# A change to a kernel

A Trainium2 kernel in raw Bass. Each change is traced through the code before it is run; then its result is given, and at the end why.

## The inputs

From the reference program:

~~~python
kernel_name = 'mk_adaln_attn_ffn_d1_seqx_r4_e9f8de'
~~~

The reference program's inputs, by name, type and shape:

~~~text
x: float32 [4, 512, 512]
cond_2048: float32 [4, 512]
L0_cond_coupling: float32 [512, 512]
L0_cond_bias: float32 [512]
L0_attn_Wqkv_w: float32 [1536, 512]
L0_attn_Wqkv_b: float32 [1536]
L0_cond2_ada_w: float32 [512, 3072]
L0_cond2_ada_b: float32 [3072]
L0_cond2_qkv_w: float32 [512, 6144]
L0_cond2_qkv_b: float32 [6144]
L0_cond2_out_w: float32 [2048, 512]
L0_cond2_out_b: float32 [512]
L0_cond2_ffn_w1: float32 [512, 2048]
L0_cond2_ffn_b1: float32 [2048]
L0_cond2_ffn_w2: float32 [2048, 512]
L0_cond2_ffn_b2: float32 [512]
L0_ffn_up_weight: float32 [2048, 512]
L0_ffn_down_weight: float32 [512, 2048]
L0_ffn_up_scale: float32 [2048]
L0_ffn_down_scale: float32 [512]
L0_ffn_output_scale: float32 [1]
~~~

## The kernel

This version passes the check below. Parts that the changes do not touch are left out, as marked.

~~~python
from contextlib import ExitStack
import numpy as np
import concourse.bass as bass
from concourse import mybir
F32 = mybir.dt.float32
F32R = mybir.dt.float32r
F16 = mybir.dt.float16
BF16 = mybir.dt.bfloat16
ALU = mybir.AluOpType
ACT = mybir.ActivationFunctionType
AX = mybir.AxisListType
P = 128
B, T, D = 4, 512, 512
C = D // P
TOK = B * T
TT = T // P
# ... lines 17 to 23 left out
SCALE = 8192.0
# ... lines 25 to 28 left out
    def __init__(self, sem, start=0):
        self.sem, self.now = sem, start
# ... lines 31 to 35 left out
TURN_AT, CHUNK, GROUPS_FROM, GROUPS0 = 8, 64, 4, 12
CHUNKS = T // CHUNK
H0, DH0 = 16, 32
STATE_SCALE, TURN_SCALE = 64.0, 256.0
PRODUCTS = ((0, 0), (0, 1), (1, 0))
KEY_SCALE = float(1.0 / np.sqrt(D // 16))
def scan_phase(nc, io, x_dram, u_dram, swapped_dram, v_dram, held):
    sems = []
    with ExitStack() as ctx:
        def sb(n, s, d): return ctx.enter_context(nc.sbuf_tensor(n, s, d))
        def ps(n): return ctx.enter_context(nc.psum_tensor(n, [P, 512], F32))
        def sem(n):
            sems.append(nc.alloc_semaphore(n))
            return sems[-1]
        xT = sb("xT", [P, C, B, T], F32)
        drive = sb("drive", [P, C, B, T], F32)
# ... lines 52 to 60 left out
        bias_s = sb("bias_s", [P, C], F32)
# ... lines 62 to 70 left out
        net = sb("net", [P, C, B], F32)
        cub = sb("cub", [P, C, B], F32)
        slope = sb("slope", [P, C, B], F32)
        known = sb("known", [P, STAGES, C, B], F32)
        twice = sb("twice", [P, C, B], F32)
        thirds = sb("thirds", [P, STAGES - 1, C, B], F32)
        mix = sb("mix", [P, C, B, 3], F32)
        gq = sb("gq", [P, 2, C, B], F32)
        gp = sb("gp", [P, 4, C, B], F32)
        drive_now = sb("drive_now", [P, C, B], F32)
        factors = sb("factors", [P, 5, C, B], F32)
        p_sum = sb("p_sum", [P, C, B], F32)
        banks = [ps(f"bank{i}") for i in range(4)]
        ada_bank, fill_bank = ps("ada_bank"), ps("fill_bank")
        turn_bank = [fill_bank, ps("turn_bank")]
        wq = wT[:, :, :, :].rearrange("p i c d -> p (i c d)").bitcast(F16).rearrange("p (a c n) -> p a c n", a=2, c=C)
        less_identity = sb("less_identity", [P, P], F16)
        states = sb("states", [P, 2, 2, C, B, CHUNK], F16)
        state = sb("state", [P, 2, C, B], F32)
        u_out = sb("u_out", [P, 2 * C, B * CHUNK], F32)
        v_out = sb("v_out", [P, 2, H0, DH0 + 1], F32)
        qk_bias = sb("qk_bias", [P, 2 * C], F32)
        ada = held["ada"]
        ada_bias = sb("ada_bias", [P, ADA], F32)
# ... lines 95 to 100 stand in the diff
        s_th = sem("s_th")
        s_tf = sem("s_tf")
        s_tl = sem("s_tl")
        s_mm = sem("s_mm")
        s_rate = sem("s_rate")
        s_net, s_third, s_psum, s_p = sem("s_net"), sem("s_third"), sem("s_psum"), sem("s_p")
        s_dve, s_pool = sem("s_dve"), sem("s_pool")
        s_now, s_factors, s_v_ones = sem("s_now"), sem("s_factors"), sem("s_v_ones")
        s_kept = sem("s_kept")
        s_table = sem("s_table")
        s_x_out, s_ada_bias, s_ada, s_ada_done = sem("s_x_out"), sem("s_ada_bias"), sem("s_ada"), sem("s_ada_done")
        s_ada_w = [sem(f"s_ada_w{i}") for i in range(ADA_SLOTS)]
        s_wq = [sem(f"s_wq{i}") for i in range(4)]
        s_qk_bias, s_key, s_turned, s_free, s_whi, s_rest = [sem("s_" + n) for n in ("qk_bias", "key", "turned", "free", "whi", "rest")]
        s_split, s_group, s_u, s_less, s_held = [sem("s_" + n) for n in ("split", "group", "u_out", "less", "held")]
        block = ctx.enter_context(nc.Block())
        x_tiles = io["x"].rearrange("b (i r p) d -> (b i) p r d", p=P, r=2)
        PAIRS = B * TT // 2
        WT = 3 * D // P
        UNSCALE = 1.0 / (STATE_SCALE * TURN_SCALE)
        FREE_TURNS = 2 * WT
        STORES = 9 * C + 4
        def chunk_of(t):
            c, at = t // CHUNK, t % CHUNK - GROUPS_FROM
            return c, at // 4 if c >= 1 and 0 <= at < 4 * GROUPS0 else None, at % 4
        def store_swapped(queue, c, g, parts):
            of = u_out[:, 2 * g:2 * g + 2, :].rearrange("p e (b t) -> p (e b) t", b=B)
            for i in parts:
                to = 16 * (i ^ 1)
                queue.dma_start(swapped_dram[to:to + 16, 2 * g * B:(2 * g + 2) * B, c * CHUNK:(c + 1) * CHUNK],
                                of[16 * i:16 * i + 16]).then_inc(s_u, 16)
        @block.sync
        def _(sp):
            sp.dma_start(coup[:, :, :], io["L0_cond_coupling"].rearrange("(c p) k -> p c k", p=P)).then_inc(s_coup, 16)
            for j in range(PAIRS):
# ... lines 136 to 142 stand in the diff
                if m >= 4:
                    sp.wait_ge(s_turned, m - 3)
                sp.dma_start(rows[:, m % 4, :], w_tiles[m]).then_inc(s_wq[m % 4], 16)
            sp.wait_ge(s_tr, C + 2 * PAIRS)
            for m in range(4):
                load_weights(m)
            with nc.allow_non_contiguous_dma(reason="bias values, once"):
                sp.dma_start(qk_bias[:, :], io["L0_attn_Wqkv_b"][0:2 * D].rearrange("(m p) -> p m", p=P)).then_inc(s_qk_bias, 16)
                sp.dma_start(ada_bias[:, :], io["L0_cond2_ada_b"].rearrange("(m p) -> p m", p=P)).then_inc(s_ada_bias, 16)
            ada_w_view = io["L0_cond2_ada_w"].rearrange("(c p) n -> p c n", p=P)
            def load_ada(e):
                if e >= ADA_SLOTS:
# ... lines 155 to 161 stand in the diff
                load_weights(m)
            for e in range(ADA_SLOTS, ADA // ADA_PER):
                load_ada(e)
            def store_qk(c, g):
                of = u_out[:, 2 * g:2 * g + 2, :].rearrange("p e (b t) -> p (e b) t", b=B)
                sp.dma_start(u_dram[:, 2 * g * B:(2 * g + 2) * B, c * CHUNK:(c + 1) * CHUNK], of).then_inc(s_u, 16)
            sp.wait_ge(s_v_ones, 1)
            def store_v(c, pair):
                for b in range(2):
                    sp.dma_start(v_dram[2 * pair + b, c * CHUNK:(c + 1) * CHUNK, :], v_out[CHUNK * b:CHUNK * b + CHUNK, pair].rearrange("p h n -> p (h n)")).then_inc(s_u, 16)
            for c in range(CHUNKS - 1):
                sp.wait_ge(s_free, FREE_TURNS + GROUPS0 * (c + 1))
                for g in range(C):
                    store_qk(c, g)
                    store_swapped(sp, c, g, range(8))
                for pair in range(2):
                    store_v(c, pair)
                if c == 0:
                    sp.wait_ge(s_ada_done, ADA)
                    sp.dma_start(held["bias_rows"][0:48, :], io["L0_cond2_qkv_b"].rearrange("(m p) -> m p", p=P)).then_inc(s_held, 16)
                    sp.dma_start(held["bias_rows"][48:52, :], io["L0_cond2_out_b"].rearrange("(m p) -> m p", p=P)).then_inc(s_held, 16)
                    sp.dma_start(held["bias_rows"][52:56, :], io["L0_cond2_ffn_b2"].rearrange("(m p) -> m p", p=P)).then_inc(s_held, 16)
                    qkv_w = io["L0_cond2_qkv_w"].rearrange("(c p) n -> p c n", p=P)
                    for x in range(2):
                        sp.dma_start(held["raw_qk"][:, x], qkv_w[:, :, x * INNER:x * INNER + DH1]).then_inc(s_held, 16)
                    sp.dma_start(held["raw_vo"], qkv_w[:, :, 2 * INNER:2 * INNER + 512]).then_inc(s_held, 16)
                    with nc.allow_non_contiguous_dma(reason="2048 bias values, once"):
# ... lines 189 to 192 left out
                    sp.dma_start(held["sin"], io["const_sin"]).then_inc(s_held, 16)
                    sp.dma_start(held["x"], x_dram[:, :, 0, :]).then_inc(s_held, 16)
                    with nc.allow_non_contiguous_dma(reason="512 bias values, once"):
                        sp.dma_start(held["v_bias"], io["L0_attn_Wqkv_b"][2 * D:3 * D].rearrange("(m p) -> p m", p=P)).then_inc(s_held, 16)
            done = FREE_TURNS + GROUPS0 * (CHUNKS - 1)
            for g in range(C):
                sp.wait_ge(s_free, done + 2 * g + 2)
                store_qk(CHUNKS - 1, g)
                store_swapped(sp, CHUNKS - 1, g, range(4))
            for pair in range(2):
                sp.wait_ge(s_free, done + 2 * C + 2 * pair + 2)
                store_v(CHUNKS - 1, pair)
            sp.wait_ge(s_held, 16 * 13)
            sp.wait_ge(s_u, 16 * STORES * CHUNKS)
        @block.scalar
        def _(act):
            act.dma_start(identity[:, :], io["const_identity"]).then_inc(s_small, 16)
            act.dma_start(cond_rows[:, :], io["cond_2048"]).then_inc(s_small, 16)
            with nc.allow_non_contiguous_dma(reason="512 bias values, once"):
                act.dma_start(bias_c[:, :], io["L0_cond_bias"].rearrange("(c p) -> p c", p=P)).then_inc(s_small, 16)
            act.wait_ge(s_small, 48)
            act.activation(less_identity[:, :], identity[:, :], ACT.Copy, scale=-1.0 / TURN_SCALE).then_inc(s_less, 1)
            act.wait_ge(s_pre, 1)
            act.activation(scratch[:, 4:8], scratch[:, 0:4], ACT.Tanh).then_inc(s_table, 1)
# ... lines 217 to 227 stand in the diff
                    act.wait_ge(s_group, GROUPS0 * (c - 1))
                act.wait_ge(s_clip, t + 1)
                act.activation(states[:, c % 2, 0, :, :, at], q[:, :, :], ACT.Copy, scale=STATE_SCALE / SCALE)
                if t >= 3:
                    act.wait_ge(s_split, t - 2)
                act.activation(state[:, t % 2], q[:, :, :], ACT.Copy, scale=STATE_SCALE / SCALE).then_inc(s_kept, 1)
            def one_step(t, behind=None):
                for s in range(STAGES):
                    u = s % 2
                    for half, at in enumerate(HALVES):
                        act.wait_ge(s_q, t * 2 * STAGES + (2 * s + half + 1))
                        act.activation(tanh_parts[:, u, at, :, 0], ys[:, s, at, :, 2], ACT.Tanh, scale=1.0 / SCALE).then_inc(s_th, 1)
                        act.activation(tanh_full[:, u, at], ys[:, s, at, :, 2], ACT.Tanh, scale=1.0 / SCALE).then_inc(s_tf, 1)
                    if s == 0 and t >= 1:
                        keep(t)
                    if behind is not None:
                        behind(s)
            def ada_block(m):
                act.activation(ada[:, m, :], ada_bank[:, m * B:(m + 1) * B], ACT.Identity, bias=ada_bias[:, m:m + 1]).then_inc(s_ada_done, 1)
            def turned_part(m, half, part):
                if part == 0:
                    act.wait_ge(s_turned, m + 1)
                else:
                    act.wait_ge(s_rest, m + 1)
                of = turn_bank[m % 2][:, half * 2 * P:(half + 1) * 2 * P].rearrange("p (c n) -> p c n", c=2)
                act.activation(wq[:, part, 2 * half:2 * half + 2, m * P:(m + 1) * P], of, ACT.Copy,
                               scale=TURN_SCALE).then_inc(s_whi if part == 0 else s_free, 1)
            def take_qk(m, bank):
                act.activation(u_out[:, m % C * 2 + m // C, :], bank[:, 0:B * CHUNK], ACT.Identity, bias=qk_bias[:, m:m + 1],
                               scale=UNSCALE if m < C else UNSCALE * KEY_SCALE).then_inc(s_free, 1)
            def take_v(pair, n, bank):
                heads = slice(n * H0 // 2, (n + 1) * H0 // 2)
                act.activation(v_out[:, pair, heads, 0:DH0], bank[:, 0:2 * P].rearrange("p (h n) -> p h n", n=DH0), ACT.Copy,
                               scale=UNSCALE).then_inc(s_free, 1)
            def take(c, g):
                act.wait_ge(s_group, GROUPS0 * (c - 1) + g + 1)
                if g == 0 and c >= 2:
                    act.wait_ge(s_u, 16 * STORES * (c - 1))
                if g < 2 * C:
                    take_qk(g, fill_bank)
                else:
                    take_v((g - 2 * C) // 2, g % 2, fill_bank)
            act.wait_ge(s_w, 2)
            for t in range(T):
                m, part = (t - TURN_AT - 1) // 2, (t - TURN_AT - 1) % 2
                first = (t - ADA_AT - ADA) * 2
# ... lines 274 to 280 stand in the diff
                else:
                    one_step(t)
                if t == TURN_AT + 2 * WT + 1:
                    act.wait_ge(s_qk_bias, 16)
                    act.activation(qk_bias[:, C:2 * C], qk_bias[:, C:2 * C], ACT.Copy, scale=KEY_SCALE).then_inc(s_key, 1)
                    act.wait_ge(s_key, 1)
                c, g, at = chunk_of(t)
                if g is not None and at == 3:
                    take(c, g)
            keep(T)
            done = GROUPS0 * (CHUNKS - 1)
            act.wait_ge(s_u, 16 * STORES * (CHUNKS - 1))
            for j in range(GROUPS0):
                act.wait_ge(s_group, done + j + 1)
                if j < 2 * C:
                    take_qk(j // 2 + j % 2 * C, banks[j % 4])
                else:
                    take_v((j - 2 * C) // 2, j % 2, banks[j % 4])
                if j % 2 == 1 and 0 <= j // 2 - 1 < C:
                    act.wait_ge(s_free, FREE_TURNS + done + j - 1)
                    store_swapped(act, CHUNKS - 1, j // 2 - 1, range(4, 8))
        @block.tensor
        def _(pe):
            pe.wait_ge(s_small, 48)
            pe.wait_ge(s_coup, 16)
            for k in range(C):
                for m in range(C):
                    last = pe.matmul(banks[k][:, m * P:(m + 1) * P], coup[:, m, k * P:(k + 1) * P], identity[:, :],
                                     is_transpose=True, start=(m == 0), stop=(m == C - 1), skip_group_check=True)
                last.then_inc(s_tr, 1)
# ... lines 311 to 322 stand in the diff
            last.then_inc(s_tr, 1)
            pe.wait_ge(s_w, 3)
            pe.wait_ge(s_ones, 1)
            def ada_part(m, k):
                e = m // ADA_PER
                if m % ADA_PER == 0 and k == 0:
                    pe.wait_ge(s_ada_w[e % ADA_SLOTS], 16 * (e // ADA_SLOTS + 1))
                at = m % ADA_PER * P
                last = pe.matmul(ada_bank[:, m * B:(m + 1) * B], ada_w[e % ADA_SLOTS][:, k, at:at + P], condT[:, k, :],
                                 start=(m == 0 and k == 0), stop=(m == ADA - 1 and k == C - 1), skip_group_check=True)
                if k == C - 1:
                    last.then_inc(s_ada, 1)
            def turn(m, c):
                if c == 0:
                    pe.wait_ge(s_wq[m % 4], 16 * (m // 4 + 1))
                    if m >= 2:
                        pe.wait_ge(s_free, 2 * (m - 1))
                last = pe.matmul(turn_bank[m % 2][:, c * P:(c + 1) * P], rows[:, m % 4, c * P:(c + 1) * P], identity[:, :],
                                 start=(c == 0), stop=False, skip_group_check=True)
                if c == C - 1:
                    last.then_inc(s_turned, 1)
            def less_high(m):
                pe.wait_ge(s_whi, 2 * m + 2)
                pe.matmul(turn_bank[m % 2][:, :].rearrange("p (c n) -> p c n", c=C), less_identity[:, :], wq[:, 0, :, m * P:(m + 1) * P],
                          start=False, stop=True, skip_group_check=True).then_inc(s_rest, 1)
            def qk_product(c, x, bank, m):
                k, (a, b) = x // 3, PRODUCTS[x % 3]
                return pe.matmul(bank[:, 0:B * CHUNK], wq[:, a, k, m], states[:, c % 2, b, k].rearrange("p b t -> p (b t)"),
# ... lines 351 to 365 left out
            def one_step(t, behind=None):
                for s in range(STAGES):
                    u, w_of = s % 2, WEIGHTS_OF[s]
                    out = banks[2 * u:2 * u + 2]
                    def low_blocks(outputs, inputs):
                        for m in outputs:
                            sums = out[m // 2][:, (m % 2) * 3 * B:(m % 2 + 1) * 3 * B].rearrange("p (b n) -> p b n", n=3)
                            for k in inputs:
                                pe.matmul(sums[:, :, 2], w_lo[:, w_of, k, m * P:(m + 1) * P], tanh_parts[:, u, k, :, 0],
                                          start=(m % 2 == 0 and k == 0), stop=False, skip_group_check=True)
                    def high_blocks(outputs, inputs):
                        for m in outputs:
                            sums = out[m // 2][:, (m % 2) * 3 * B:(m % 2 + 1) * 3 * B].rearrange("p (b n) -> p b n", n=3)
                            for k in inputs:
                                last = pe.matmul(sums[:, :, 1:3], w_hi[:, w_of, k, m * P:(m + 1) * P], tanh_parts[:, u, k],
                                                 start=False, stop=(m % 2 == 1 and k == C - 1), skip_group_check=True)
                        return last
                    pe.wait_ge(s_th, t * 2 * STAGES + (2 * s + 1))
                    low_blocks((0, 1, 2, 3), (0, 1))
                    pe.wait_ge(s_th, t * 2 * STAGES + (2 * s + 2))
                    low_blocks((0, 1, 2, 3), (2, 3))
                    pe.wait_ge(s_tl, t * 2 * STAGES + (2 * s + 1))
                    high_blocks((0, 1), (0, 1))
                    pe.wait_ge(s_tl, t * 2 * STAGES + (2 * s + 2))
                    high_blocks((0, 1), (2, 3)).then_inc(s_mm, 1)
                    high_blocks((2, 3), (0, 1, 2, 3)).then_inc(s_mm, 1)
                    if behind is not None:
                        behind(s)
            def plain(first, count):
                with pe.Fori(0, count // PE_UNROLL) as steps:
                    for i in range(PE_UNROLL):
                        one_step(steps * PE_UNROLL + (i + first))
            plain(0, TURN_AT)
            for t in range(TURN_AT, ADA_AT):
                m, odd = (t - TURN_AT) // 2, (t - TURN_AT) % 2
                if odd:
                    one_step(t, lambda s: less_high(m) if s == STAGES - 1 else None)
                else:
                    one_step(t, lambda s: turn(m, s))
            for m in range(ADA):
                one_step(ADA_AT + m, lambda s: ada_part(m, s))
            plain(ADA_AT + ADA, CHUNK - ADA_AT - ADA)
            pe.wait_ge(s_free, FREE_TURNS)
            for c in range(1, CHUNKS):
                at, free = c * CHUNK, FREE_TURNS + GROUPS0 * (c - 1)
                plain(at, GROUPS_FROM)
                at += GROUPS_FROM
                pe.wait_ge(s_split, c * CHUNK)
                with pe.Fori(0, 2 * C) as m:
                    for i in range(4):
                        one_step(m * 4 + (at + i), behind(i, lambda x: qk_product(c - 1, x, fill_bank, bass.ds(m * P, P)), m + free))
                at, free = at + 8 * C, free + 2 * C
                for pair in range(2):
                    with pe.Fori(0, 2) as n:
                        for i in range(4):
                            one_step(n * 4 + (at + i),
                                     behind(i, lambda x: v_product(c - 1, x, fill_bank, pair, bass.ds(n * (2 * P) + 2 * D, 2 * P)), n + free))
                    at, free = at + 8, free + 2
                plain(at, (c + 1) * CHUNK - at)
            pe.wait_ge(s_q, T * 2 * STAGES + 2)
            for j in range(GROUPS0):
                if j >= 4:
                    pe.wait_ge(s_free, FREE_TURNS + GROUPS0 * (CHUNKS - 1) + j - 3)
                if j == 0:
                    pe.wait_ge(s_split, T)
                for x in range(12):
                    if j < 2 * C:
                        m = j // 2 + j % 2 * C
                        last = qk_product(CHUNKS - 1, x, banks[j % 4], slice(m * P, (m + 1) * P))
                    else:
                        at = 2 * D + j % 2 * 2 * P
                        last = v_product(CHUNKS - 1, x, banks[j % 4], (j - 2 * C) // 2, slice(at, at + 2 * P))
                last.then_inc(s_group, 1)
        @block.vector
        def _(v):
            v.memset(scratch[:, 0:4], 0.0).then_inc(s_pre, 1)
            v.wait_ge(s_small, 48)
            v.tensor_scalar(bias_s[:, :], bias_c[:, :], SHIFT_P, SCALE, ALU.subtract, ALU.mult).then_inc(s_bias, 1)
            for k in range(C):
                v.wait_ge(s_tr, k + 1)
                for i, gain in enumerate((H, 2 * H, H / 3)):
                    v.tensor_scalar(wT[:, i, k, :], banks[k][:, :], gain * SCALE, None, ALU.mult).then_inc(s_ev, 1)
            v.wait_ge(s_ev, 3 * C)
# ... lines 449 to 458 stand in the diff
            v.wait_ge(s_w, 3)
# ... lines 460 to 465 stand in the diff
            v.tensor_scalar(ys[:, 0, :, :, 2], condT[:, :, :], SCALE, None, ALU.mult).then_inc(s_q, 2)
            v.wait_ge(s_q, 2)
            v.wait_ge(s_ones, 1)
            n = 0
            marks = {}
            def own(name, ins):
                nonlocal n
                ins.then_inc(s_dve, 1)
                n += 1
                marks[name] = n
            def after(name):
                if name in marks:
                    v.wait_ge(s_dve, marks[name])
            def stt(out, in0, scalar, in1, op0=ALU.mult, op1=ALU.add):
                return v.scalar_tensor_tensor(out=out, in0=in0, scalar=scalar, in1=in1, op0=op0, op1=op1)
            def low_part(t, s, half):
                u, at = s % 2, HALVES[half]
                v.wait_ge(s_tf, t * 2 * STAGES + (2 * s + half + 1))
                v.tensor_tensor(tanh_parts[:, u, at, :, 1], tanh_full[:, u, at], tanh_parts[:, u, at, :, 0],
                                ALU.subtract).then_inc(s_tl, 1)
            def result(t, s, between=None):
                u, to = s % 2, (s + 1) % STAGES
                for half, at in enumerate(HALVES):
                    v.wait_ge(s_mm, t * 2 * STAGES + (2 * s + half + 1))
                    if half == 0 and s != 2:
                        after("base")
                    v.tensor_tensor_scan(ys[:, to, at].rearrange("p c b n -> p (c b n)"), mix[:, at].rearrange("p c b n -> p (c b n)"),
                                         banks[2 * u + half][:, 0:C // 2 * B * 3], 0.0, ALU.mult, ALU.add).then_inc(s_q, 1)
                    if half == 0 and between is not None:
                        between()
            def cubed(y, gain=1.0):
                own("cub", stt(cub[:, :, :], y, -gain / (3.0 * SCALE * SCALE), y, ALU.mult, ALU.mult))
# ... lines 498 to 503 left out
            def stage_0(t):
                v.wait_ge(s_q, t * 2 * STAGES + 2)
                v.tensor_scalar(q[:, :, :], ys[:, 0, :, :, 2], -CLAMP * SCALE, CLAMP * SCALE, ALU.max, ALU.min).then_inc(s_clip, 1)
# ... lines 507 to 555 left out
            def stage_3(t):
# ... lines 557 to 560 left out
                low_part(t, 3, 1)
                sloped(y3, THIRD + GAIN[3])
                v.wait_ge(s_psum, t + 1)
                own("moved", stt(p_new[:, :, :], rate[:, 3], EPSILON * H / 3, p_sum[:, :, :]))
                after("slope")
                own("base", v.tensor_tensor(mix[:, :, :, 1], slope[:, :, :], known[:, 3], ALU.add))
                after("moved")
                v.tensor_scalar(p[:, :, :], p_new[:, :, :], (-CLAMP - SHIFT_P) * SCALE, (CLAMP - SHIFT_P) * SCALE,
                                ALU.max, ALU.min).then_inc(s_p, 1)
                result(t, 3)
            for t in range(T):
                stage_0(t)
                stage_1(t)
                stage_2(t)
                stage_3(t)
            v.wait_ge(s_q, T * 2 * STAGES + 2)
            v.tensor_scalar(q[:, :, :], ys[:, 0, :, :, 2], -CLAMP * SCALE, CLAMP * SCALE, ALU.max, ALU.min).then_inc(s_clip, 1)
        @block.gpsimd
        def _(g):
            f = EPSILON * H / 3
            values = [1 - 4 * THIRD, H / 3, f, 2 * f]
            by_rest, by_third_h, by_f, by_two_f = [factors[:, i] for i in range(len(values))]
            for i, value in enumerate(values):
                last = g.memset(factors[:, i], value)
# ... lines 585 to 591 stand in the diff
            def own(ins):
                nonlocal n
                ins.then_inc(s_pool, 1)
                n += 1
                return n
            def after(mark):
                g.wait_ge(s_pool, mark)
            def state_low(t, of, c, at):
                g.wait_ge(s_kept, t)
                high, low = [states[:, c % 2, part, :, :, bass.ds(at, 1)].rearrange("p c b o -> p c (b o)") for part in (0, 1)]
                tt(low, state[:, of], high, ALU.subtract).then_inc(s_split, 1)
            def one_step(t, low=None):
                g.tensor_copy(drive_now[:, :, :], drive[:, :, :, bass.ds(t, 1)].rearrange("p c b o -> p c (b o)")).then_inc(s_now, 1)
                g.wait_ge(s_now, t + 1)
                g.wait_ge(s_p, t + 1)
                tt(net[:, :, :], drive_now[:, :, :], p[:, :, :], ALU.subtract).then_inc(s_net, 1)
                g.wait_ge(s_clip, t + 1)
                g.wait_ge(s_rate, t * 3 + 1)
                own(tt(gq[:, 0], q[:, :, :], by_rest, ALU.mult))
                g.wait_ge(s_net, t + 1)
                of_net = own(tt(gq[:, 1], net[:, :, :], by_third_h, ALU.mult))
                if low is not None:
                    state_low(t, *low)
                after(of_net)
                tt(thirds[:, 0], gq[:, 0], gq[:, 1], ALU.add).then_inc(s_third, 1)
                g.wait_ge(s_rate, t * 3 + 2)
                own(tt(gp[:, 0], rate[:, 0], by_f, ALU.mult))
                g.wait_ge(s_rate, t * 3 + 3)
                both = own(tt(gp[:, 1], rate[:, 1], rate[:, 2], ALU.add))
                after(both)
                both = own(tt(gp[:, 2], gp[:, 1], by_two_f, ALU.mult))
                after(both)
                both = own(tt(gp[:, 3], gp[:, 2], gp[:, 0], ALU.add))
                after(both)
                tt(p_sum[:, :, :], gp[:, 3], p[:, :, :], ALU.add).then_inc(s_psum, 1)
            def settle():
                nonlocal n
                g.sem_clear(s_pool)
# ... lines 630 to 635 stand in the diff
                with g.Fori(0, CHUNK // UNROLL - 1) as steps:
                    settle()
                    for i in range(UNROLL):
                        one_step(steps * UNROLL + (c * CHUNK + UNROLL + i), (i % 2, c, steps * UNROLL + (UNROLL + i - 1)))
            state_low(T, T % 2, CHUNKS - 1, CHUNK - 1)
    nc.clear_and_free_semaphores(sems)
    nc.all_engine_barrier()
PARTS = (0, 1)
def product(pe, out, weight, activation, chunks):
    n = 0
    for k in range(chunks):
        for a, b in PRODUCTS:
            last = pe.matmul(out, weight(a, k), activation(b, k), start=(n == 0), stop=(n == 3 * chunks - 1))
            n += 1
    return last
M0 = D // P
NEG_INF = -10000.0
ROUND_TILES = ((0, 1), (2,), (3,))
ROUND_BLOCKS = [[(i, j) for i in tiles for j in range(i + 1)] for tiles in ROUND_TILES]
ROUNDS = B * M0 * 3
class Tile:
    def __init__(self, n):
        self.n, self.row, self.g, self.of_k = n, n // (2 * M0), n // 2 % M0, n % 2 == 1
        self.m = M0 + self.g if self.of_k else self.g
# ... lines 660 to 671 left out
def causal_phase(nc, io, x_dram, u_dram, swapped_dram, v_dram, xa_dram, held):
    sems = []
    with ExitStack() as ctx:
        def sb(n, s, d=F32): return ctx.enter_context(nc.sbuf_tensor(n, s, d))
        def sem(n):
            sems.append(nc.alloc_semaphore(n))
            return sems[-1]
        def ps(n): return ctx.enter_context(nc.psum_tensor(n, [P, 512], F32))
# ... lines 680 to 688 left out
        val = sb("val", [P, 2, TT, H0, DH0 + 1])
# ... lines 690 to 695 left out
        tokens = sb("o_tokens", [P, TT, D])
# ... lines 697 to 794 left out
        def _(pe):
# ... lines 796 to 836 left out
            def turn_back(row, c):
# ... lines 838 to 841 left out
                for i in range(TT):
                    last = pe.matmul(turn_bank[use % 2][:, i * P:(i + 1) * P], tokens[:, i, c * P:(c + 1) * P], identity[:, :],
                                     is_transpose=True, start=(i == 0), stop=(i == TT - 1), skip_group_check=True)
# ... lines 845 to 862 left out
        def _(act):
            def rotated_high(t):
# ... lines 865 to 867 left out
                act.activation(qk[0][:, t.m, :], turned[:, :], ACT.Copy).then_inc(s_rhi, 1)
            def exps(k, j):
# ... lines 870 to 872 left out
                for n, (at, wide) in enumerate(pieces(k)):
                    last = act.activation(probs[:, k % 2, j, at:at + wide], score_bank[j][:, at:at + wide], ACT.Exp, bias=shift[:, j, n:n + 1])
                last.then_inc(s_exped, 1)
            def copied(k, j):
# ... lines 877 to 879 left out
                act.activation(pt[:, k % 2, j, 0:width(k)], turn_bank[use_of[k, j] % 2][:, 0:width(k)], ACT.Copy).then_inc(s_freed_act, 1)
# ... lines 881 to 954 left out
TILES_V = TT
# ... lines 956 to 959 left out
class Plan:
    def __init__(self):
# ... lines 962 to 965 left out
        for u in range(HEADS):
# ... lines 967 to 973 left out
            elif g >= 1:
# ... lines 975 to 988 left out
        last = len(self.norms) - 1
# ... lines 990 to 1003 left out
def attention_phase(nc, io, xa_dram, n1_dram, n2_dram, base_dram, held):
    sems = []
    plan = Plan()
    with ExitStack() as ctx:
        def sb(n, s, d=F32): return ctx.enter_context(nc.sbuf_tensor("t_" + n, s, d))
        def ps(n): return ctx.enter_context(nc.psum_tensor("t_" + n, [P, 512], F32))
        def sem(n):
            sems.append(nc.alloc_semaphore("t_" + n))
            return sems[-1]
        score_bank, turn_bank = [ps(f"scores{i}") for i in range(2)], [ps(f"turned{i}") for i in range(2)]
        out_bank, bank = ps("out"), [ps(f"bank{i}") for i in range(3)]
# ... lines 1015 to 1017 left out
        bias = sb("bias", [P, 56])
# ... lines 1019 to 1024 left out
        val = [sb(f"v{p}", [P, 2, TT, GROUP * DH1], F32R) for p in PARTS]
        att = [sb(f"a{p}", [P, 2, GROUP, T], F32R) for p in PARTS]
        pt = [sb(f"pt{p}", [P, TT, TT, P], F32R) for p in PARTS]
        peak, shift, sums, inverse = [sb(n, [P, TT]) for n in ("peak", "shift", "sums", "inverse")]
# ... lines 1029 to 1031 left out
        s_bturn, s_bias, s_own = sem("bturn"), sem("bias"), sem("own")
# ... lines 1033 to 1153 left out
        def _(pe):
            def free(unit):
# ... lines 1156 to 1160 left out
                elif before.kind == "mean":
                    pe.wait_ge(s_cent, C * before.a + C)
                elif before.kind == "var":
# ... lines 1164 to 1174 left out
            def project(unit):
# ... lines 1176 to 1189 left out
                elif unit.kind == "v":
# ... lines 1191 to 1209 left out
            def scores(u, i):
# ... lines 1211 to 1214 left out
                elif i == 0:
# ... lines 1216 to 1219 left out
            def turn(u, i):
# ... lines 1221 to 1223 left out
                for j in range(TT):
                    last = pe.matmul(turn_bank[i % 2][:, j * P:(j + 1) * P], probs[:, i, j * P:(j + 1) * P], identity[:, :], is_transpose=True,
                                     start=(j == 0), stop=(j == TT - 1), skip_group_check=True)
                last.then_inc(s_turned, 1)
            def values(u):
# ... lines 1229 to 1232 left out
                if h == 0:
                    pe.wait_ge(s_ulo, plan.place["v", group, TT - 1].i + 1)
                n = 0
                for j in range(TT):
                    for a, b in PRODUCTS:
                        last = pe.matmul(out_bank[:, :], val[a][:, group % 2, j, h * DH1:(h + 1) * DH1], pt[b][:, :, j, :],
                                         start=(n == 0), stop=(n == 3 * TT - 1))
# ... lines 1240 to 1266 left out
            for i in range(TT):
# ... lines 1268 to 1272 left out
        def _(act):
            def weights_high(h):
                for x in range(2):
# ... lines 1276 to 1278 left out
                    act.activation(w_qk[0][:, x], raw_qk[:, x], ACT.Copy).then_inc(s_qkhi, 1)
            def weights_vo_high(w):
# ... lines 1281 to 1284 left out
                act.activation(w_vo[0][:, :, :], raw_vo[:, :, :], ACT.Copy).then_inc(s_vohi, 1)
            def take(unit):
                act.wait_ge(s_proj, unit.n + 1)
                of = bank[unit.n % 3]
                if unit.kind == "v":
                    if unit.a >= 2:
                        act.wait_ge(s_valued, GROUP * (unit.a - 1))
                    act.activation(val[0][:, unit.a % 2, unit.b, :], of[:, :], ACT.Copy).then_inc(s_uhi, 1)
# ... lines 1293 to 1296 left out
                act.activation((q_p, k_p)[x][0][:, :], of[:, :], ACT.Identity, bias=bias[:, x * H1 + unit.a % H1:x * H1 + unit.a % H1 + 1]).then_inc(s_uhi, 1)
            def high(u, i):
# ... lines 1299 to 1301 left out
                act.activation(pt[0][:, i], turn_bank[i % 2][:, :].rearrange("p (j t) -> p j t", j=TT), ACT.Copy).then_inc(s_high, 1)
            def exp(u, i):
# ... lines 1304 to 1306 left out
                act.activation(probs[:, i, :], score_bank[i % 2][:, :], ACT.Exp, bias=shift[:, i:i + 1], scale=SCORE_SCALE,
                               accum_out=sums[:, i:i + 1]).then_inc(s_exped, 1)
            def att_high(u):
# ... lines 1310 to 1313 left out
                act.activation(att[0][:, group % 2, h, :], out_bank[:, :], ACT.Identity,
                               bias=bias[:, 2 * H1 + u % H1:2 * H1 + u % H1 + 1]).then_inc(s_ahi, 1)
            def norm_high(j, c):
# ... lines 1317 to 1319 left out
                elif kind == 2:
# ... lines 1321 to 1323 left out
                act.activation(parts[0][:, c, :], norm_source(j)[:, c, :], ACT.Copy).then_inc(s_nxhi, 1)
# ... lines 1325 to 1327 left out
            def norm_square_high(j, c):
                act.wait_ge(s_nsq, C * j + c + 1)
                act.wait_ge(s_cent, C * j + C)
                act.activation(parts[0][:, c, :], src[:, c, :], ACT.Copy).then_inc(s_nqhi, 1)
# ... lines 1332 to 1334 left out
            def norm_out_high(j, c):
# ... lines 1336 to 1338 left out
                act.activation(norm_out(j)[0][:, c, :], centred[:, c, :], ACT.Identity, bias=ada[:, at, row:row + 1]).then_inc(s_nohi, 1)
            def norm_base(j, c):
# ... lines 1341 to 1343 left out
                act.activation(carried[row % 2][:, c, :], carried[row % 2][:, c, :], ACT.Identity, bias=gated[:, 1, c, row:row + 1]).then_inc(s_ncar, 1)
            def start_row(row):
                act.wait_ge(s_car[row % 2], 16 * (row // 2 + 1))
                for c in range(C):
                    act.activation(carried[row % 2][:, c, :], carried[row % 2][:, c, :], ACT.Identity, bias=gated[:, 0, c, row:row + 1]).then_inc(s_start, 1)
# ... lines 1349 to 1407 left out
            for i in range(TT):
# ... lines 1409 to 1421 left out
        def _(v):
# ... lines 1423 to 1428 left out
            def take(unit):
# ... lines 1430 to 1447 left out
                v.scalar_tensor_tensor(out=lo, in0=of[:, :], scalar=bias[:, at:at + 1], in1=hi.bitcast(F32), op0=ALU.add,
# ... lines 1449 to 1456 left out
            def low(u, i):
                v.wait_ge(s_high, 4 * u + i + 1)
                v.tensor_tensor(pt[1][:, i], turn_bank[i % 2][:, :].rearrange("p (j t) -> p j t", j=TT), pt[0][:, i].bitcast(F32),
# ... lines 1460 to 1466 left out
            def att_low(u):
                group, h = u // GROUP, u % GROUP
                v.wait_ge(s_ahi, u + 1)
                v.scalar_tensor_tensor(out=att[1][:, group % 2, h, :], in0=out_bank[:, :], scalar=bias[:, 2 * H1 + u % H1:2 * H1 + u % H1 + 1],
# ... lines 1471 to 1513 left out
            v.tensor_copy(bias[:, :], score_bank[0][:, 0:56]).then_inc(s_bias, 1)
            v.wait_ge(s_bias, 1)
            for kind in (1, 2):
                at = SCALES[kind]
                v.tensor_scalar(one_plus[:, kind - 1], ada[:, at:at + C, :], 1.0, None, ALU.add)
                for b in range(B):
                    last = v.tensor_tensor(gated[:, kind - 1, :, b], ada[:, GATES[kind]:GATES[kind] + C, b], bias[:, 48 + C * (kind - 1):48 + C * kind], ALU.mult)
# ... lines 1521 to 1573 left out
            for i in range(TT):
# ... lines 1575 to 1599 left out
def ffn_phase(nc, io, sign, parts_dram, base_dram, result, held=None):
    with ExitStack() as ctx:
        tag = "b_" if sign else "g_"
        def sb(n, s, d=F32): return ctx.enter_context(nc.sbuf_tensor(tag + n, s, d))
        def sem(n): return ctx.enter_context(nc.semaphore(tag + n))
# ... lines 1605 to 1628 left out
        if sign:
# ... lines 1630 to 1632 left out
            tokens = sb("tokens", [P, TT, D])
            down_scale, output_scale = sb("down_scale", [P, C]), sb("output_scale", [P, 1])
            s_ident, s_tr = sem("ident"), sem("tr")
# ... lines 1636 to 1657 left out
        def _(sp):
            def load(n):
                if n >= RAW:
                    if sign:
                        sp.wait_ge(s_tr, 4 * (n - RAW + 1))
# ... lines 1663 to 1687 left out
            for b in range(B):
# ... lines 1689 to 1696 left out
                if sign:
                    for i in range(TT):
                        sp.wait_ge(s_tok, b * TT + i + 1)
                        sp.dma_start(result[b, i * P:(i + 1) * P, :], tokens[:, i, :]).then_inc(s_out, 16)
            if sign:
                sp.wait_ge(s_out, 16 * B * TT)
# ... lines 1703 to 1710 left out
        def _(pe):
            def turn(q):
# ... lines 1713 to 1720 left out
                last.then_inc(s_tr, 1)
            def turn_back(b, i):
                if i == 0:
                    pe.wait_ge(s_done, C * (b + 1))
                if b * TT + i >= 2:
                    pe.wait_ge(s_tok, b * TT + i - 1)
# ... lines 1727 to 1730 left out
            def hidden(g):
                b, j = g // HT, g % HT
                if j == 0:
                    if sign:
                        pe.wait_ge(s_xlo, b + 1)
                    elif b >= 1:
# ... lines 1737 to 1751 left out
            def output(g):
# ... lines 1753 to 1761 left out
                for m in range(C):
# ... lines 1763 to 1767 left out
                    elif m == C - 1:
# ... lines 1769 to 1774 left out
            for g in range(B * HT):
# ... lines 1776 to 1780 left out
                if sign and g >= HT and TOKENS_AT <= g % HT < TOKENS_AT + TT:
                    turn_back(g // HT - 1, g % HT - TOKENS_AT)
                output(g)
            if sign:
                for i in range(TT):
# ... lines 1786 to 1789 left out
        def _(act):
            def ready(n):
                act.wait_ge(s_raw[n % RAW], raw_count(n))
                act.activation(part(0, n), raw[n % RAW], ACT.Copy).then_inc(s_whi, 1)
            def sign_of(q):
                n, r = q // 4, q % 4
                i = n // 2
                act.wait_ge(s_tr, q + 1)
                to = w1[0][:, r, 512 * i:512 * (i + 1)] if n % 2 == 0 else w2[0][:, 4 * i + r, :]
                act.activation(to, tb[q % 2][:, :], ACT.Sign).then_inc(s_whi, 1)
            def x_high(b):
# ... lines 1801 to 1803 left out
                act.activation(x_p[0][b % 2], x32[:, b % 2], ACT.Copy).then_inc(s_xhi, 1)
# ... lines 1805 to 1815 left out
            for g in range(B * HT):
# ... lines 1817 to 1820 left out
                if sign:
                    act.activation(h[g % 2], hb[g % 2][:, :], ACT.Relu, scale=per_hidden[:, j:j + 1]).then_inc(s_act, 1)
                else:
                    act.activation(h[g % 2], hb[g % 2][:, :], ACT.Gelu, bias=per_hidden[:, j:j + 1]).then_inc(s_act, 1)
# ... lines 1825 to 1830 left out
                act.activation(h_p[0][:, g % 2, :], h[g % 2], ACT.Copy).then_inc(s_hhi, 1)
                if b == 0:
# ... lines 1833 to 1835 left out
                    elif FIRST_LOADS + j < LOADS:
# ... lines 1837 to 1840 left out
        def _(v):
# ... lines 1842 to 1850 left out
            def finish(b):
                if sign or b >= 1:
                    v.wait_ge(s_base, 16 * (b + (1 if sign else 0)))
                for m in range(C):
                    v.wait_ge(s_acc, C * b + m + 1)
                    if sign and b >= 1 and m == 0:
                        v.wait_ge(s_tt, TT * b)
                    v.scalar_tensor_tensor(out=(final if sign else base)[:, m, :], in0=acc[m][:, :], scalar=gate[:, m, ROWS[b]:ROWS[b] + 1],
                                           in1=base[:, m, :], op0=ALU.mult, op1=ALU.add).then_inc(s_done, 1)
            def take_tokens(b, i):
                v.wait_ge(s_tt, b * TT + i + 1)
                if b >= 1:
                    v.wait_ge(s_out, 16 * ((b - 1) * TT + TT))
# ... lines 1864 to 1874 left out
            for g in range(B * HT):
# ... lines 1876 to 1883 left out
                if sign and b >= 1 and TOKENS_AT <= j < TOKENS_AT + TT:
                    take_tokens(b - 1, j - TOKENS_AT)
            finish(B - 1)
            if sign:
                for i in range(TT):
# ... lines 1889 to 1903 left out
def program(nc, io, out):
# ... lines 1905 to 1913 left out
    with ExitStack() as outer:
# ... lines 1915 to 1921 left out
        later.update(tensors(outer, [("probs", [P, TT, T], F32), ("carried1", [P, C, T], F32)]))
# ... lines 1923 to 1939 left out
~~~

## The check

Each version is built for the chip and then run in the instruction-level simulator with its race detector on. The run must end, and the outputs must be finite and agree with the reference within bounds. A version can fail by a data race, a semaphore race, a deadlock, NaN or inf, wrong values, a read of memory that it has not written, or a refusal by the build. The simulator fills memory that was never written with NaN and refuses most reads of bytes that still belong to an earlier tile.

## Change 1, to the kernel above

~~~diff
--- before.py
+++ after.py
@@ -95,6 +95,7 @@
         ada_w = [xT[:, i, 0:ADA_PER, :].rearrange("p b t -> p (b t)").rearrange("p (k n) -> p k n", k=C) for i in range(ADA_SLOTS)]
         s_rows = [sem(f"s_rows{i}") for i in range(2)]
         s_coup, s_small, s_tr, s_ev, s_w, s_pre = [sem("s_" + n) for n in ("coup", "small", "tr", "ev", "w", "pre")]
+        s_xev = sem("s_xev")
         s_bias, s_drive, s_ones = sem("s_bias"), sem("s_drive"), sem("s_ones")
         s_q = sem("s_q")
         s_clip = sem("s_clip")
@@ -136,7 +137,7 @@
                 if j >= 2:
                     sp.wait_ge(s_tr, C + 2 * (j - 1))
                 sp.dma_start(rows[:, 2 * (j % 2):2 * (j % 2) + 2, :], x_tiles[j]).then_inc(s_rows[j % 2], 16)
-            sp.wait_ge(s_ev, 3 * C + 2 * PAIRS)
+            sp.wait_ge(s_xev, 2 * PAIRS)
             sp.dma_start(x_dram, xT[:, :, :, :]).then_inc(s_x_out, 16)
             w_tiles = io["L0_attn_Wqkv_w"].rearrange("(m p) k -> m p k", p=P)
             def load_weights(m):
@@ -155,7 +156,7 @@
                     sp.wait_ge(s_ada, (e - ADA_SLOTS + 1) * ADA_PER)
                 sp.dma_start(ada_w[e % ADA_SLOTS], ada_w_view[:, :, e * ADA_PER * P:(e + 1) * ADA_PER * P]).then_inc(s_ada_w[e % ADA_SLOTS], 16)
             sp.wait_ge(s_x_out, 16)
-            sp.wait_ge(s_drive, 2 * PAIRS)
+            sp.wait_ge(s_drive, B + B * C)
             for e in range(ADA_SLOTS):
                 load_ada(e)
             for m in range(4, WT):
@@ -217,11 +218,18 @@
             act.wait_ge(s_bias, 1)
             for j in range(2 * PAIRS):
                 b, i = j // TT, j % TT
-                act.wait_ge(s_ev, 3 * C + j + 1)
-                for c in range(C):
-                    last = act.activation(drive[:, c, b, i * P:(i + 1) * P], xT[:, c, b, i * P:(i + 1) * P], ACT.Identity,
-                                          bias=bias_s[:, c:c + 1], scale=SCALE)
-                last.then_inc(s_drive, 1)
+                act.wait_ge(s_tr, C + j + 1)
+                act.activation(xT[:, :, b, i * P:(i + 1) * P], banks[j % 4][:, :].rearrange("p (c t) -> p c t", c=C), ACT.Copy).then_inc(s_xev, 1)
+                if i == 1:
+                    act.wait_ge(s_xev, j)
+                    for c in range(C):
+                        last = act.activation(drive[:, c, b, 0:P], xT[:, c, b, 0:P], ACT.Identity, bias=bias_s[:, c:c + 1], scale=SCALE)
+                    last.then_inc(s_drive, 1)
+            def driven(n):
+                b, c = n // C, n % C
+                if n == 0:
+                    act.wait_ge(s_xev, 2 * PAIRS)
+                act.activation(drive[:, c, b, P:T], xT[:, c, b, P:T], ACT.Identity, bias=bias_s[:, c:c + 1], scale=SCALE).then_inc(s_drive, 1)
             def keep(t):
                 c, at = (t - 1) // CHUNK, (t - 1) % CHUNK
                 if at == 0 and c >= 2:
@@ -274,7 +282,9 @@
                 if t == ADA_AT + ADA:
                     act.wait_ge(s_ada_bias, 16)
                     act.wait_ge(s_ada, ADA)
-                if 0 <= m < WT:
+                if t < TURN_AT:
+                    one_step(t, lambda s: driven(2 * t + s - 1) if s in (1, 2) else None)
+                elif 0 <= m < WT:
                     one_step(t, lambda s: turned_part(m, s - 1, part) if s in (1, 2) else None)
                 elif 0 <= first < ADA:
                     one_step(t, lambda s: ada_block(first + s - 1) if s in (1, 2) else None)
@@ -311,12 +321,15 @@
             for j in range(2 * PAIRS):
                 if j % 2 == 0:
                     pe.wait_ge(s_rows[(j // 2) % 2], 16 * (j // 4 + 1))
-                pe.wait_ge(s_ev, 3 * (j + 1) if j < C else 2 * C + j + 1)
+                if j < C:
+                    pe.wait_ge(s_ev, 3 * (j + 1))
+                else:
+                    pe.wait_ge(s_xev, j - 3)
                 for c in range(C):
                     last = pe.matmul(banks[j % 4][:, c * P:(c + 1) * P], rows[:, j % 4, c * P:(c + 1) * P], identity[:, :],
                                      is_transpose=True, start=(c == 0), stop=(c == C - 1), skip_group_check=True)
                 last.then_inc(s_tr, 1)
-            pe.wait_ge(s_ev, 2 * C + 2 * PAIRS + 1)
+            pe.wait_ge(s_xev, 2 * PAIRS - 3)
             for c in range(C):
                 last = pe.matmul(banks[0][:, c * B:(c + 1) * B], cond_rows[:, c * P:(c + 1) * P], identity[0:B, 0:B],
                                  start=(c == 0), stop=(c == C - 1), skip_group_check=True)
@@ -449,10 +462,6 @@
             v.tensor_copy(w_hi[:, :, :, :], wT[:, :, :, :]).then_inc(s_w, 1)
             v.wait_ge(s_w, 1)
             v.tensor_tensor(w_lo[:, :, :, :], wT[:, :, :, :], w_hi[:, :, :, :], ALU.subtract).then_inc(s_w, 1)
-            for j in range(2 * PAIRS):
-                b, i = j // TT, j % TT
-                v.wait_ge(s_tr, C + j + 1)
-                v.tensor_copy(xT[:, :, b, i * P:(i + 1) * P], banks[j % 4][:, :].rearrange("p (c t) -> p c t", c=C)).then_inc(s_ev, 1)
             v.wait_ge(s_tr, C + 2 * PAIRS + 1)
             condv = banks[0][:, 0:C * B].rearrange("p (c b) -> p c b", c=C)
             v.tensor_copy(condT[:, :, :], condv).then_inc(s_w, 1)
@@ -460,6 +469,7 @@
             v.memset(mix[:, :, :, 0], 0.0)
             v.memset(mix[:, :, :, 2], 1.0)
             v.tensor_scalar(p[:, :, :], condT[:, :, :], SHIFT_P, SCALE, ALU.subtract, ALU.mult).then_inc(s_p, 1)
+            v.wait_ge(s_xev, 2 * PAIRS)
             for i in range(4):
                 last = v.memset(banks[i][:, 0:C // 2 * B * 3], 1.0)
             last.then_inc(s_ones, 1)
@@ -585,7 +595,7 @@
             last.then_inc(s_factors, 1)
             g.memset(v_out[:, :, :, DH0], 1.0).then_inc(s_v_ones, 1)
             g.wait_ge(s_factors, 1)
-            g.wait_ge(s_drive, 2 * PAIRS)
+            g.wait_ge(s_drive, B)
             n = 0
             def tt(out, a, b, op):
                 return g.tensor_tensor(out, a, b, op)
@@ -630,6 +640,8 @@
                 n = 0
             for c in range(CHUNKS):
                 settle()
+                if c * CHUNK == P:
+                    g.wait_ge(s_drive, B + B * C)
                 for i in range(UNROLL):
                     t = c * CHUNK + i
                     one_step(t, (t % 2, (t - 1) // CHUNK, (t - 1) % CHUNK) if t >= 1 else None)
~~~

### Trace

1. The diff, hunk by hunk.
 - A semaphore `s_xev` is allocated.
 - SP's store of `xT` to `x_dram` waits `s_xev >= 2 * PAIRS` instead of `s_ev`.
 - SP's first `load_ada` calls wait `s_drive >= B + B * C` instead of `2 * PAIRS`. These write `ada_w`, which lies over `xT`.
 - ACT now copies `banks[j % 4]` to `xT`, computes `drive[:, c, b, 0:P]` early, and gains `driven(n)` for `drive[:, c, b, P:T]`.
 - ACT's loop calls `driven` for `t < TURN_AT`.
 - PE's bank-reuse waits and its cond wait move to `s_xev`.
 - The DVE loop that evacuated x tiles is removed.
 - DVE waits `s_xev` before the `memset` of the four banks.
 - Pool waits `s_drive >= B`, and waits for all of it at `c * CHUNK == P`.

2. Constants: B=4, C=4, TT=4, P=128, T=512, so PAIRS=8 and there are 16 x tiles. `s_ev` had 12 increments from the coupling copies plus 16 from tiles; now it ends at 12. `s_xev` ends at 16. `s_tr` is 4 after the couplings, 20 after the tiles and 21 after cond. Every printed wait on `s_ev` that remains asks for at most 12: PE's `3 * (j + 1)` gives 3, 6, 9, 12 for j<4, and DVE's is `3 * C`. None is stranded.

3. Are banks reused safely by PE? For j=0, PE waits `s_ev >= 3`: the three DVE reads of bank 0 are done. For j=4 it waits `s_xev >= 1`, so tile 0 has left bank 0. For j=9 it waits 6, so tiles 0 to 5 are out, and tile 5 was bank 1's last. For j=15 it waits 12, covering tile 11 in bank 3. Cond writes `banks[0]` after `s_xev >= 13`, that is, tiles 0 to 12, and tile 12 was the last in bank 0. The old 25 minus 12 is the same 13. All reuse is ordered.

4. ACT's side: `act.wait_ge(s_tr, C + j + 1)` is 5 for j=0 and 20 for j=15, each following that tile's last transpose. The Trainium skill's PSUM page says ScalarE reads PSUM in any dtype at element alignment; the source here is fp32 `[P, 4, 128]`, and the destination `xT[:, :, b, i*P:(i+1)*P]` has the same shape. `ACT.Copy` of PSUM to SBUF is an ordinary form. `s_bias` is waited for before the loop, so `bias_s` is ready.

5. Does DVE share a bank with ACT? DVE reads coupling banks 1 to 3 while ACT may read bank 0, and PE admits a tile to a bank only after DVE's three reads of it. Later `condv` is read from bank 0 after `s_tr >= 21` while ACT may still read banks 1 to 3 (tiles 13 to 15). Tile 12's read precedes PE's cond write through `s_xev`, and the cond write precedes DVE through `s_tr`. The `memset` writes all four banks, and `v.wait_ge(s_xev, 2 * PAIRS)` stands before it. With the removed block went 16 `s_tr` waits on DVE; the surviving wait for 21 subsumes them.

6. ACT read-after-write on `xT`. At i=1, j=4b+1, `act.wait_ge(s_xev, j)` means tiles 0 to 4b are complete: j=1 needs 1, j=13 needs 13. The drive piece reads only tile i=0, which is tile 4b. The increments come from one strict FIFO engine, so the count identifies the tiles. `driven(0)` waits 16 before any read of `P:T`. That closes this dependence with semaphores rather than queue order.

7. Coverage of `drive`. The early part gives `0:P` for every c and b, with one increment per b: `s_drive` reaches 4. The lambda runs `driven(2t + s - 1)` for s=1,2: t=0 gives n=0,1; t=4 gives 8,9; t=7 gives 14,15. With `b, c = n // C, n % C` all sixteen pairs appear once, so `s_drive` ends at 4+16=20, which is `B + B * C`. The branch `t < TURN_AT` comes before `0 <= m < WT`; for t<8, m=(t-9)//2 is negative, so it displaces no turned part, and `first` is negative for t<8 since the ada steps start after the turn steps.

8. Does Pool read `drive` too early? `g.wait_ge(s_drive, B)` proves `0:128` for all b. Pool's steps in c=0 and c=1 read t=0 to 127. c=2 starts at t=128, and there `g.wait_ge(s_drive, 20)` precedes the unrolled steps; c=3 to 7 follow it. Could ACT's writes of `P:T` collide with Pool's strided read at t? The element sets are disjoint. Only a detector using bounding ranges would object, but the passing version already had DVE writing tile j+1 of `xT`, strided across c, beside ACT reading tile j, with nothing ordering those two.

9. `xT` overwritten by ada weights. SP waits `s_x_out >= 16` and `s_drive >= 20`, so the store has landed and all `driven` reads are over; ACT's in-order increments make 20 unique. The store itself begins after `s_xev >= 16` and only reads beside ACT's reads.

10. Is there a cycle? SP blocks at `s_drive >= 20` until ACT finishes t=7, stage 2. By then `load_weights(0..3)` and the bias loads have been issued, and steps 0 to 7 use neither ada weights nor `wq`. Pool starts at `s_drive >= 4`, which ACT reaches before its own loop. The weight loads that PE turns 0 to 3 need are issued by then; m=4 follows the first ada loads. PE's cond wait needs ACT's tile 12, which needs only PE's tile 12. The row loads wait on `s_tr` as before. No circular wait appears.

11. `wq` lies over `wT`: ACT's first write to it comes after `act.wait_ge(s_w, 2)`, which follows the `w_lo` read. This does not depend on the removed block. Lines 507 to 560 are partly left out, so a DVE read of `drive` there cannot be examined; printed code reads it only through Pool's `drive_now`.

12. Values: tiles are copied in fp32 and `drive` uses the same scale and bias over the same elements. One added semaphore joins `sems`, so it is cleared with the others.

13. No fault is found. The riskiest new access is Pool's `drive` read while ACT is still filling `P:T`; the `s_drive` wait at `c * CHUNK == P` closes it. The second is the bank `memset`, closed by the `s_xev` wait of 16. The version should pass.

Verdict before the run: it passes the check (chance of passing: 90 in 100).

### Result

The version passed the check.

## Why change 1 passed

A near version failed with a data race:

~~~text
PsumBankConflict: PSUM bank conflict (core 0): DVE WRITE(bank1) and the earlier Activation READ(bank1) both use PSUM bank 1, partitions 0-31, and nothing orders them: the earlier instruction is Activation instruction #31 and engine DVE is only synchronized with Activation instructions through #30.
Prior Instruction I-492 : ACT Activation wait:S[s_tr]>=18 out=[dt.float32@xT_set+1664:[[8192, 128], [2048, 4], [1, 128]]] in=[dt.float32@bank1_set:[[512, 128], [1, 512]], 0, 1, 0] func=ActivationFunctionType.Copy  update:S[s_xev]++1
Current Instruction I-43561 : DVE Memset out=[dt.float32@bank1_set:[[512, 128], [1, 24]]] mode=Const constant=1065353216 
~~~

From that version to this one:

~~~diff
--- before.py
+++ after.py
@@ -470,4 +470,5 @@
             v.memset(mix[:, :, :, 2], 1.0)
             v.tensor_scalar(p[:, :, :], condT[:, :, :], SHIFT_P, SCALE, ALU.subtract, ALU.mult).then_inc(s_p, 1)
+            v.wait_ge(s_xev, 2 * PAIRS)
             for i in range(4):
                 last = v.memset(banks[i][:, 0:C // 2 * B * 3], 1.0)
~~~

The easiest place to break is the `memset` of `banks[i]` on DVE, because ACT now reads the same banks. The removed DVE loop had evacuated all 16 tiles itself, so those reads and the `memset` were on one engine, with DVE's own `v.wait_ge(s_w, 3)`, on its later `condT` copy, between them. The surviving `v.wait_ge(s_tr, C + 2 * PAIRS + 1)`, 21, orders DVE only after PE's cond matmul, and that matmul waits `s_xev, 2 * PAIRS - 3`, 13: tiles 0 to 12. Tiles 13 to 15, in banks 1 to 3, stay uncovered.

`v.wait_ge(s_xev, 2 * PAIRS)` closes them: 16 means all ACT copies are done. It is the only line in which the near version differs. Its message names ACT's copy waiting `s_tr` >= 18, which is j=13, bank 1, `xT` offset 1664 (3 × 512 + 128), against DVE's memset of bank 1. DVE was synchronized through Activation instruction #30, by count tile 12's copy if ACT's three DMA starts are numbered too. Bank 0 was safe, as tile 12 was its last.

The rule is on the PSUM page and in the message: two engines must not touch one bank and quadrant unordered. The page lists ScalarE reads against VectorE writes as colliding.

On a chip. No chip run of this version is shown, and a pass in the simulator leaves that open.

The trace in hindsight. The forecast was right. Step 5 decided it: it named banks 1 to 3, tiles 13 to 15, and the wait of 16 before the memset, exactly the pair in the near version's message. Its counts recompute: 25 - 12 = 13 for cond, 4 + 16 = 20 for `s_drive`, 2 × 64 = 128 for Pool's second wait. Step 7's place for the ada steps and step 11's reads of `drive` lean on lines left out. The pass settles, for the simulator, step 8's doubt about strided neighbours in `drive` and step 10's search for a cycle.

To carry over. When PSUM evacuation moves from one engine to another, recheck every later write by the old engine to those banks: count which tiles an indirect wait through PE really covers, and look for a direct wait covering the last ones.
